# A change to a kernel

A Trainium2 kernel in raw Bass. Each change is traced through the code before it is run; then its result is given, and at the end why.

## The reference

~~~python
import numpy as np
import jax
import jax.numpy as jnp
def _softmax(x, axis=-1):
    return jax.nn.softmax(x, axis=axis)
def _gelu(x):
    return jax.nn.gelu(x, approximate=True)
def _silu(x):
    return jax.nn.silu(x)
def _sigmoid(x):
    return jax.nn.sigmoid(x)
def _layernorm(x, axis=-1, eps=1e-05):
    m = jnp.mean(x, axis=axis, keepdims=True)
    v = jnp.var(x, axis=axis, keepdims=True)
    return (x - m) / jnp.sqrt(v + eps)
def _scatter_add(tgt, idx, src, axis=0):
    return tgt.at[idx].add(src)
def _segment_sum(src, seg, n):
    return jax.ops.segment_sum(src, seg, n)
kernel_name = 'mk_gnn_ffn_d1_gnn_r8_d2da37'
def setup_inputs(seed: int=0):
    np.random.seed(seed)
    _w = jnp.asarray
    def _rec_inputs():
        import jax
        import jax.numpy as jnp
        _gk = jax.random.key(seed)
        x = -0.0003713 + 1 * jax.random.normal(jax.random.fold_in(_gk, 1), (6250, 256), jnp.float32)
        src = jax.random.randint(jax.random.fold_in(_gk, 2), (200000,), 0, 6250, jnp.int32)
        dst = jnp.minimum((6250 * jax.random.uniform(jax.random.fold_in(_gk, 3), (200000,)) ** 2.0).astype(jnp.int32), 49999)
        _o = jnp.argsort(dst, stable=True)
        src = src[_o]
        dst = dst[_o]
        return (x, src, dst)
    x, src, dst = _rec_inputs()
    def _L0_gnn_setup():
        import jax, jax.numpy as jnp
        import numpy as np
        N_NODES = 6250
        def _gcn_norm(edge_index, num_nodes):
            src, dst = (edge_index[0], edge_index[1])
            loop = jnp.arange(num_nodes, dtype=src.dtype)
            src = jnp.concatenate([src, loop])
            dst = jnp.concatenate([dst, loop])
            deg = jax.ops.segment_sum(jnp.ones_like(dst, dtype=jnp.float32), dst, num_segments=num_nodes)
            dinv = jax.lax.rsqrt(deg)
            norm = dinv[src] * dinv[dst]
            return (src, dst, norm)
        def _gcn_conv(x, W, b, src, dst, norm, num_nodes):
            h = x @ W
            msg = h[src] * norm[:, None]
            agg = jax.ops.segment_sum(msg, dst, num_segments=num_nodes)
            return agg + b
        key = jax.random.key(seed)
        ks = jax.random.split(key, 8)
        in_dim, hidden_dim, out_dim = (256, 256, 256)
        x = jax.random.normal(ks[0], (N_NODES, in_dim), dtype=jnp.float32)
        edge_index = jax.random.randint(ks[1], (2, 200000), 0, N_NODES, dtype=jnp.int32)
        def glorot(k, fan_in, fan_out):
            s = jnp.sqrt(6.0 / (fan_in + fan_out)).astype(jnp.float32)
            return jax.random.uniform(k, (fan_in, fan_out), jnp.float32, -s, s)
        return {'x': x, 'W1': glorot(ks[2], in_dim, hidden_dim), 'b1': jnp.zeros((hidden_dim,), jnp.float32), 'W2': glorot(ks[3], hidden_dim, hidden_dim), 'b2': jnp.zeros((hidden_dim,), jnp.float32), 'W3': glorot(ks[4], hidden_dim, out_dim), 'b3': jnp.zeros((out_dim,), jnp.float32), 'edge_index': edge_index}
    _L0_gnn_all = _L0_gnn_setup()
    _L0_gnn_in = {k: v for k, v in _L0_gnn_all.items() if k in ('W1', 'b1', 'W2', 'b2', 'W3', 'b3')}
    del _L0_gnn_all
    def _L0_ffn_setup():
        import jax, jax.numpy as jnp
        import numpy as np
        B, S, D = (8, 512, 256)
        H = 4 * D
        CAPACITY = 0.5
        key = jax.random.key(seed)
        ks = jax.random.split(key, 6)
        x = jax.random.normal(ks[0], (B, S, D), dtype=jnp.float32)
        attention_mask = jnp.zeros((B, 1, 1, S), dtype=jnp.float32)
        wr = jax.random.normal(ks[1], (D, 1), dtype=jnp.float32) * 0.02
        br = jnp.zeros((1,), dtype=jnp.float32)
        w1 = jax.random.normal(ks[2], (D, H), dtype=jnp.float32) * 0.02
        b1 = jnp.zeros((H,), dtype=jnp.float32)
        w2 = jax.random.normal(ks[3], (H, D), dtype=jnp.float32) * 0.02
        b2 = jnp.zeros((D,), dtype=jnp.float32)
        return {'x': x, 'attention_mask': attention_mask, 'wr': wr, 'br': br, 'w1': w1, 'b1': b1, 'w2': w2, 'b2': b2}
    _L0_ffn_all = _L0_ffn_setup()
    _L0_ffn_in = {k: v for k, v in _L0_ffn_all.items() if k in ('attention_mask', 'wr', 'br', 'w1', 'b1', 'w2', 'b2')}
    del _L0_ffn_all
    return {'x': x, 'src': src, 'dst': dst, 'L0_gnn_W1': _L0_gnn_in['W1'], 'L0_gnn_b1': _L0_gnn_in['b1'], 'L0_gnn_W2': _L0_gnn_in['W2'], 'L0_gnn_b2': _L0_gnn_in['b2'], 'L0_gnn_W3': _L0_gnn_in['W3'], 'L0_gnn_b3': _L0_gnn_in['b3'], 'L0_ffn_attention_mask': _L0_ffn_in['attention_mask'], 'L0_ffn_wr': _L0_ffn_in['wr'], 'L0_ffn_br': _L0_ffn_in['br'], 'L0_ffn_w1': _L0_ffn_in['w1'], 'L0_ffn_b1': _L0_ffn_in['b1'], 'L0_ffn_w2': _L0_ffn_in['w2'], 'L0_ffn_b2': _L0_ffn_in['b2']}
def reference(x, src, dst, L0_gnn_W1, L0_gnn_b1, L0_gnn_W2, L0_gnn_b2, L0_gnn_W3, L0_gnn_b3, L0_ffn_attention_mask, L0_ffn_wr, L0_ffn_br, L0_ffn_w1, L0_ffn_b1, L0_ffn_w2, L0_ffn_b2):
    import jax
    import jax.numpy as jnp
    def _L0_gnn_ref(x, W1, b1, W2, b2, W3, b3, edge_index):
        import jax, jax.numpy as jnp
        import numpy as np
        N_NODES = 6250
        def _gcn_norm(edge_index, num_nodes):
            src, dst = (edge_index[0], edge_index[1])
            loop = jnp.arange(num_nodes, dtype=src.dtype)
            src = jnp.concatenate([src, loop])
            dst = jnp.concatenate([dst, loop])
            deg = jax.ops.segment_sum(jnp.ones_like(dst, dtype=jnp.float32), dst, num_segments=num_nodes)
            dinv = jax.lax.rsqrt(deg)
            norm = dinv[src] * dinv[dst]
            return (src, dst, norm)
        def _gcn_conv(x, W, b, src, dst, norm, num_nodes):
            h = x @ W
            msg = h[src] * norm[:, None]
            agg = jax.ops.segment_sum(msg, dst, num_segments=num_nodes)
            return agg + b
        num_nodes = x.shape[0]
        src, dst, norm = _gcn_norm(edge_index, num_nodes)
        h = jax.nn.relu(_gcn_conv(x, W1, b1, src, dst, norm, num_nodes))
        h = jax.nn.relu(_gcn_conv(h, W2, b2, src, dst, norm, num_nodes))
        return _gcn_conv(h, W3, b3, src, dst, norm, num_nodes)
    def _L0_ffn_ref(x, attention_mask, wr, br, w1, b1, w2, b2):
        import jax, jax.numpy as jnp
        import numpy as np
        B, S, D = (8, 512, 256)
        H = 4 * D
        CAPACITY = 0.5
        b, s, d = x.shape
        weights = (jnp.einsum('bsd,do->bso', x, wr) + br)[..., 0]
        k = max(1, int(CAPACITY * s))
        kk = k - 1 if k > 1 else 1
        _, idx = jax.lax.top_k(weights, k)
        sel_idx = idx[:, :kk]
        sel = jnp.take_along_axis(x, sel_idx[:, :, None], axis=1)
        h = jax.nn.gelu(jnp.einsum('bkd,dh->bkh', sel, w1) + b1)
        y = jnp.einsum('bkh,hd->bkd', h, w2) + b2
        w_sel = jnp.take_along_axis(weights, sel_idx, axis=1)
        y = y * w_sel[..., None]
        batch_idx = jnp.arange(b)[:, None]
        processed = jnp.zeros_like(x).at[batch_idx, sel_idx].set(y)
        return processed + x
    edge_index = jnp.stack([src, dst])
    x = x + _L0_gnn_ref(_layernorm(x, axis=-1), L0_gnn_W1, L0_gnn_b1, L0_gnn_W2, L0_gnn_b2, L0_gnn_W3, L0_gnn_b3, edge_index)
    x = x + _L0_ffn_ref(_layernorm(x, axis=-1)[None], L0_ffn_attention_mask, L0_ffn_wr, L0_ffn_br, L0_ffn_w1, L0_ffn_b1, L0_ffn_w2, L0_ffn_b2)[0]
    return x
_drawn_inputs = setup_inputs
def setup_inputs(seed=0):
    import zlib
    import numpy as np
    out = dict(_drawn_inputs(seed))
    spreads = {'L0_gnn_b1': (0.0, 0.288),
     'L0_gnn_b2': (0.0, 0.1),
     'L0_gnn_b3': (0.0, 0.1),
     'L0_ffn_b1': (0.0, 0.8),
     'L0_ffn_b2': (0.0, 0.733)}
    factors = {'L0_gnn_W1': 7.881, 'L0_ffn_wr': 3.912, 'L0_ffn_w1': 4.614, 'L0_ffn_w2': 4.286}
    for name, (base, spread) in spreads.items():
        noise = np.random.default_rng([zlib.crc32(name.encode()), seed]).standard_normal(out[name].shape)
        drawn = base * np.exp(spread * noise) if base else spread * noise
        out[name] = jnp.asarray(drawn.astype(out[name].dtype))
    for name, factor in factors.items():
        out[name] = (out[name] * factor).astype(out[name].dtype)
    return out
~~~

## The kernel

This version passes the check below. Parts that the changes do not touch are left out, as marked.

~~~python
from contextlib import ExitStack
import math
import numpy as np
import concourse.bass as bass
from concourse import mybir
ALU = mybir.AluOpType
ACT = mybir.ActivationFunctionType
AX = mybir.AxisListType
F32 = mybir.dt.float32
F16 = mybir.dt.float16
I32 = mybir.dt.int32
RED = bass.bass_isa.ReduceOp
P = 128
D = 256
HALVES = D // P
N = 6250
TILES = -(-N // P)
NP = TILES * P
LAST = N - (TILES - 1) * P
E = 200000
EJ = 13
ET = P * EJ
ETILES = -(-E // P)
W = 8
WC = W * TILES
WINDOWS = NP // W
WCOLS = -(-WINDOWS // P)
WTAIL = WINDOWS - (WCOLS - 1) * P
BLK = 448
BLOCKS = NP // BLK
PAIRS = BLOCKS // 2
PAIR_TILES = 2 * BLK // P
MIDDLE = PAIR_TILES // 2
PAIR_W = 2 * W
BW = BLK // PAIR_W
BWIN = BLK // W
HW = P // W // 2
# ... lines 38 to 44 stand in the diff
MARGIN = 3.9
HID = 4 * D
HM = HID // P
KEEP = max(1, int(0.5 * N)) - 1
ASCALE = 0.25
EPS = 1e-5
BN = 6
EARLY = 4
LAG = 2
PIECES = (0, 1, 3, 7, 14, 21, 28, 35, 42)
def quota(w):
    reach = [math.sqrt(min(d, N) / N) for d in (w * W, w * W + W)]
    n = E * (reach[1] - reach[0])
    return max(1, math.ceil((n + MARGIN * math.sqrt(n)) / P))
QUOTA = [quota(w) for w in range(WINDOWS)]
CH = -(-sum(QUOTA) // P)
QUOTA[-1] += CH * P - sum(QUOTA)
STEPS = CH * P
FIRST = [sum(QUOTA[:w]) for w in range(WINDOWS + 1)]
WINDOW_OF = [w for w in range(WINDOWS) for _ in range(QUOTA[w])]
RUNS = [(w, next((v for v in range(w, WINDOWS) if QUOTA[v] != QUOTA[w]), WINDOWS))
        for w in range(WINDOWS) if w == 0 or QUOTA[w] != QUOTA[w - 1]]
def build(nc, x, dst_rows, edges, gw, gb, wr, br, w1, b1, w2, b2, out):
    ctx = ExitStack()
    with ctx:
        def sb(name, shape, dt):
            return ctx.enter_context(nc.sbuf_tensor(name, shape, dt))
        def sem(name):
            return ctx.enter_context(nc.semaphore(name))
        adj = nc.dram_tensor("adj", (BLOCKS, P, TILES * BLK), F16, kind="Internal").ap()
        dinv_dram = nc.dram_tensor("dinv_dram", (TILES, P), F32, kind="Internal").ap()
        turned_xn = nc.dram_tensor("turned_xn", (PAIRS, P, 2 * BLK * HALVES), F32, kind="Internal").ap()
        big_a = sb("big_a", [P, TILES * D], F32)
# ... lines 78 to 84 stand in the diff
        dinv_col = root_col[:, PAIR_TILES:PAIR_TILES + TILES]
        ident = sb("ident", [P, P], F32)
        ones = sb("ones", [P, P], F32)
        ones16 = sb("ones16", [P, P], F16)
        peaks = sb("peaks", [P, TILES], F32)
        route = sb("route", [P, TILES], F32)
        gw_sb = sb("gw_sb", [P, 3, HALVES, D], F32)
        gb_sb = sb("gb_sb", [P, 3, HALVES], F32)
        b2_b, b1_sb, br_b = sb("b2_b", [P, D], F32), sb("b1_sb", [P, HM], F32), sb("br_b", [P, 1], F32)
        wr_b = sb("wr_b", [P, D], F32)
        small = sb("small", [P, 16], F32)
        smalli = sb("smalli", [P, 8], I32)
        hh = big_a[:].bitcast(F16).rearrange("p (q n) -> p q n", q=2)
        blocks16 = [big_a[:].bitcast(F16)[:, 0:TILES * BLK].rearrange("p (s d) -> p s d", s=TILES),
                    big_b[:].rearrange("p (s d) -> p s d", s=TILES)]
        chunk = big_b[:].rearrange("p (c k d) -> p c k d", c=CHUNKS, k=KC)
        build_adjacency(nc, sem, dst_rows, edges, x, adj, big_a, big_b, row_space, root_col, feat_all, ident, ones, ones16,
                        gw, gb, wr, br, b1, b2, gw_sb, gb_sb, b1_sb, wr_b, br_b, b2_b, small, blocks16)
        for l in range(3):
            layer(nc, sem, l, adj, feat, hh, chunk, row_space, dinv_row, dinv_col, gw_sb, gb_sb, small, smalli, peaks, ident,
                  dinv_dram, x, wr_b, route, turned_xn)
        finish(nc, sem, feat, big_a, big_b, ones, small, smalli, route, turned_xn, br_b, w1, b1_sb, w2, b2_b, out)
def build_adjacency(nc, sem, dst_rows, edges, x, adj, big_a, big_b, row_space, root_col, feat_all, ident, ones, ones16,
                    gw, gb, wr, br, b1, b2, gw_sb, gb_sb, b1_sb, wr_b, br_b, b2_b, small, blocks16):
    with ExitStack() as ctx:
        def sb(name, shape, dt):
            return ctx.enter_context(nc.sbuf_tensor(name, shape, dt))
        def ps(name, shape, dt):
            return ctx.enter_context(nc.psum_tensor(name, shape, dt))
        def carve(area, at, n):
            at[0] += n
            return area[:, at[0] - n:at[0]]
        at_a, at_b, at_r = [0], [0], [0]
        rows = carve(big_a, at_a, ET)
        larger = carve(big_a, at_a, EJ * WINDOWS // 2).bitcast(F16).rearrange("p (j w) -> p j w", j=EJ)
        window_i = carve(big_a, at_a, STEPS).bitcast(I32)
        iota_i = carve(big_a, at_a, WC).bitcast(I32)
        thr_i = carve(big_a, at_a, WINDOWS).bitcast(I32)
        later = big_b[:].bitcast(F32)
        offset_i = carve(later, at_b, STEPS).bitcast(I32)
        offset_f = carve(later, at_b, STEPS)
        spans = [(c, k) for c in range(CH) for k in range(WINDOW_OF[c * P] // P, WINDOW_OF[c * P + P - 1] // P + 1)]
        pick = carve(later, at_b, len(spans) * P).rearrange("p (i s) -> p i s", s=P)
        thr16 = carve(later, at_b, WINDOWS // 2).bitcast(F16)
        lo_row = carve(later, at_b, WINDOWS + 1)
        quota_row = carve(later, at_b, WINDOWS)
        window_f = carve(big_a, at_a, STEPS)
        gathered = feat_all[:, LAG + TILES - CH:LAG + TILES, :]
        found_rows = carve(later, at_b, WCOLS * P).rearrange("p (k e) -> p k e", k=WCOLS)
        running = sb("running", [P, P], F32)
        first_j, per_tile = sb("first_j", [P, EJ], F32), sb("per_tile", [P, EJ], F32)
        before = sb("before", [1, P], F32)
        carry = sb("carry", [P, 1], F32)
        col_i, col_f, thr_col = sb("col_i", [P, WCOLS], I32), sb("col_f", [P, WCOLS], F32), sb("thr_col", [P, WCOLS], F32)
        tile_i, inside, low = sb("tile_i", [P, WCOLS], I32), sb("inside", [P, WCOLS], F32), sb("low", [P, WCOLS], F32)
        step_i, step_w = sb("step_i", [P, CH], I32), sb("step_w", [P, CH], F32)
        part_i = sb("part_i", [P, 1], I32)
        part_f = sb("part_f", [P, 1], F32)
        order = sb("order", [P, 1], F32)
        rounds_f, rounds_i = sb("rounds_f", [1, 4], F32), sb("rounds_i", [1, 2], I32)
        rest = sb("rest", [P, WINDOWS], F32)
        hi_i = sb("hi_i", [P, 2, P], I32)
        key_f, slo_f = sb("key_f", [P, 2, P], F32), sb("slo_f", [P, 2, P], F32)
        more = sb("more", [P, 8], F32)
# ... lines 149 to 158 stand in the diff
        root_pair = sb("root_pair", [P, 2 * BLK], F32)
        moments = sb("moments", [P, 4], F32)
        junk = sb("junk", [P, D], F32)
        total, minus_mean, spread_of, rstd = (moments[:, i:i + 1] for i in range(4))
# ... lines 163 to 169 stand in the diff
        c_init, c_pool, c_dve, weights_in, first_in, rows_in = (sem(n) for n in (
            "c_init", "c_pool", "c_dve", "weights_in", "first_weights_in", "rows_in"))
        p_carry, p_tiles, p_steps, p_order, p_sum, low_out = (sem(n) for n in (
            "p_carry", "p_tiles", "p_steps", "p_order", "p_colsum", "low_out"))
        row_in = [sem(f"row_in{k}") for k in range(WCOLS)]
        pair_in = [sem(f"pair_in{c}") for c in range(CH)]
        chunk_f, chunk_t = sem("chunk_unpacked"), sem("chunk_turned")
        hot, used, evac, deg, degout, free, over, passed = (sem(n) for n in (
            "hot", "used", "evac", "deg", "degout", "free", "over", "passed"))
        stored, x_early, x_late, x_tail, cols, cols_out = (sem(n) for n in (
            "stored", "x_early", "x_late", "x_tail", "cols", "cols_out"))
        moment, l_root, l_cent, l_rec, l_n, l_t, l_o, l_mm, l_h = (sem(n) for n in (
            "moment", "l_root", "l_centred", "l_reciprocal", "l_normed", "l_turned", "l_stationary", "l_product", "l_h"))
        more_step, more_in, more_ready, more_sum, more_out = (sem(n) for n in (
            "more_step", "more_in", "more_hot", "more_sum", "more_out"))
        pw = [ps(f"pw{i}", [P, 2, 512], F32) for i in range(2)]
        pd, pc, px, ph = (ps(n, [P, 512], F32) for n in ("degrees", "roots_by_node", "turned_x", "product"))
        chunk_ps = pc[:, 256:512].rearrange("p (r s) -> p r s", r=2)
        by_rows = pw[0][:, 0, :]
        counted = pw[0][:, 1, 0:WCOLS]
        offsets = pw[0][:, 1, 64:64 + CH]
        own_window = pw[0][:, 1, 128:128 + CH]
        colsum = px
        disorder = pc[:, 200:201]
# ... lines 194 to 200 stand in the diff
                def done(ins, name=None):
                    steps["all"] += 1
                    if name:
                        steps[name] = steps["all"]
                    ins.then_inc(c_dve, 1)
                    dve.wait_ge(c_dve, steps["all"])
                done(dve.memset(ones[:], 1.0))
                done(dve.memset(zeros16[:], 0.0))
                done(dve.memset(ones16[:], 1.0), "ones")
                dve.wait_ge(c_pool, 2)
                done(dve.tensor_copy(thr16, thr_i))
                done(dve.tensor_copy(col_f[:], col_i[:]))
                done(dve.tensor_scalar(thr_col[:], col_f[:], float(W), None, ALU.mult))
                dve.wait_ge(rows_in, 16)
                done(dve.tensor_reduce(per_tile[:], rows.rearrange("p (j e) -> p j e", j=EJ), AX.X, ALU.max))
                done(dve.tensor_tensor_scan(first_j[:], per_tile[:], per_tile[:], -1.0, ALU.max, ALU.max), "row ends")
                dve.wait_ge(c_init, 2)
                done(dve.tensor_copy(diagonal[:], ident[:, 0:W]))
                done(dve.memset(before[:, 0:1], -1.0))
                dve.wait_ge(p_carry, 1)
                done(dve.tensor_tensor_scan(before[:, 1:P], by_rows[0:1, 0:P - 1], ident[0:1, 1:P], -1.0, ALU.max,
                                            ALU.max), "before")
                dve.wait_ge(p_carry, 2)
                done(dve.tensor_copy(carry[:], by_rows[:, 128:129]))
                done(dve.tensor_scalar(per_tile[:], first_j[:], carry[:], None, ALU.max))
                for j in range(EJ):
                    done(dve.tensor_scalar(larger[:, j, :], thr16, per_tile[:, j:j + 1], None, ALU.is_gt),
                         f"larger {j}")
                dve.wait_ge(c_pool, TABLES)
                done(dve.tensor_copy(window_f[0:1], window_i[0:1]))
                done(dve.tensor_copy(offset_f[0:1], offset_i[0:1]), "rows of steps")
                dve.wait_ge(p_tiles, 1)
                done(dve.tensor_copy(tile_i[:], counted), "tile of each window")
                falls = larger[:].rearrange("p j w -> p (j w)").bitcast(F32)[:, 0:ET - 1]
                done(dve.tensor_tensor(falls, rows[:, 0:ET - 1], rows[:, 1:ET], ALU.is_gt))
                done(dve.tensor_reduce(order[:], falls, AX.X, ALU.max))
                done(dve.tensor_tensor(carry[:], carry[:], rows[:, 0:1], ALU.is_gt))
                done(dve.tensor_tensor(order[:], order[:], carry[:], ALU.max), "order")
                dve.wait_ge(first_in, 16)
                done(dve.scalar_tensor_tensor(absw[:], gw_sb[:, 0], -1.0, gw_sb[:, 0], ALU.mult, ALU.max), "magnitudes")
                for i, (c, k) in enumerate(spans):
# ... lines 242 to 248 stand in the diff
                    dve.wait_ge(row_in[k], 16)
                    done(dve.tensor_tensor_scan(running[0:n], found_rows[0:n, k], found_rows[0:n, k], -1.0, ALU.max, ALU.max))
                    done(dve.tensor_scalar(running[0:n], running[0:n], thr_col[0:n, k:k + 1], 0.0, ALU.is_lt, ALU.add,
                                           accum_out=inside[0:n, k:k + 1]))
                done(dve.scalar_tensor_tensor(low[:], counted, float(P), inside[:], ALU.mult, ALU.add), "low")
                dve.wait_ge(p_steps, 1)
                done(dve.tensor_scalar(step_i[:], offsets, float(E), None, ALU.min), "edge of each step")
                done(dve.tensor_scalar(step_w[:], own_window, float(W), None, ALU.mult))
                def unpack(c):
                    par = c % 2
                    pairs = gathered[:, c, :].bitcast(I32).rearrange("p (e i) -> p i e", i=2)
                    dve.wait_ge(pair_in[c], 16)
                    if c >= 2:
                        dve.wait_ge(chunk_t, c - 1)
                    done(dve.tensor_scalar(hi_i[:, par], pairs[:, 1], 7, None, ALU.arith_shift_right))
                    done(dve.tensor_scalar(key_f[:, par], pairs[:, 0], step_w[:, c:c + 1], float(TILES), ALU.subtract,
                                           ALU.mult))
                    done(dve.tensor_tensor(key_f[:, par], key_f[:, par], hi_i[:, par], ALU.add))
                    done(dve.scalar_tensor_tensor(slo_f[:, par], hi_i[:, par], float(-P), pairs[:, 1], ALU.mult, ALU.add),
                         f"unpacked {c}")
                def settle(c):
                    s = slice(c * P, c * P + P)
                    dve.wait_ge(chunk_t, c + 1)
                    done(dve.tensor_copy(key[:, s], chunk_ps[:, 0]))
                    done(dve.tensor_copy(slo[:, s], chunk_ps[:, 1]), f"settled {c}")
# ... lines 274 to 286 stand in the diff
                    done(dve.memset(lo_row[:, WINDOWS:WINDOWS + 1], float(E)))
                    done(dve.tensor_copy(part_f[:], part_i[:]))
                    done(dve.tensor_tensor(rest[:], lo_row[:, 1:WINDOWS + 1], lo_row[:, 0:WINDOWS], ALU.subtract))
                    done(dve.tensor_tensor(rest[:], rest[:], quota_row, ALU.subtract))
                    done(dve.tensor_reduce(rounds_f[:, 0:1], rest[0:1], AX.X, ALU.max))
                    done(dve.tensor_scalar(rounds_f[:, 0:1], rounds_f[:, 0:1], 0.0, float(P - 1), ALU.max, ALU.add))
                    done(dve.tensor_copy(rounds_i[:, 0:1], rounds_f[:, 0:1]))
                    done(dve.tensor_scalar(rounds_i[:, 0:1], rounds_i[:, 0:1], 7, None, ALU.arith_shift_right))
                    done(dve.tensor_copy(rounds_f[:, 0:1], rounds_i[:, 0:1]))
                    dve.wait_ge(p_order, 1)
                    done(dve.tensor_scalar(rounds_f[:, 1:2], disorder[0:1], 0.0, float(ETILES), ALU.is_gt, ALU.mult))
                    done(dve.tensor_tensor(rounds_f[:, 0:1], rounds_f[:, 0:1], rounds_f[:, 1:2], ALU.max))
                    done(dve.tensor_scalar(rounds_f[:, 1:2], rounds_f[:, 0:1], 1.0, float(BWIN - 1), ALU.min, ALU.mult))
                    done(dve.tensor_scalar(rounds_f[:, 1:2], rounds_f[:, 1:2], 1.0, None, ALU.add))
                    done(dve.tensor_scalar(rounds_f[:, 0:1], rounds_f[:, 0:1], 1.0, None, ALU.max))
                    done(dve.tensor_copy(rounds_i[:], rounds_f[:, 0:2]))
                    done(dve.tensor_tensor(rest[:], lo_row[:, 0:WINDOWS], quota_row, ALU.add))
                    done(dve.tensor_scalar(rest[:], rest[:], part_f[:], None, ALU.add), "rounds")
                dve.wait_ge(p_sum, 1)
                done(dve.tensor_reduce(small[:, 1:2], colsum[:, 0:D], AX.X, ALU.max))
                done(dve.tensor_scalar(small[:, 1:2], small[:, 1:2], 1.01 * D ** 0.5, None, ALU.mult), "bound")
                unpack(0)
                unpack(1)
                settle(0)
                j = 0
                for g in range(TILES):
                    for u in range(HW * 2):
                        w = g * HW * 2 + u
# ... lines 315 to 322 stand in the diff
                        if w == HW:
                            count_rounds()
                    dve.wait_ge(l_root, g + 1)
                    dve.reciprocal(rstd, rstd).then_inc(l_rec, 1)
                dve.wait_ge(weights_in, 144)
            @block.tensor
            def _(pe):
                def turn_chunk(c):
                    pe.wait_ge(c_dve, steps[f"unpacked {c}"])
                    if c:
                        pe.wait_ge(c_dve, steps[f"settled {c - 1}"])
                    pe.transpose(chunk_ps[:, 0], key_f[:, c % 2], ident[:])
                    pe.transpose(chunk_ps[:, 1], slo_f[:, c % 2], ident[:]).then_inc(chunk_t, 1)
                def window(w):
                    v, h = w // 2, w % 2
                    bank = pw[v % 2][:, h, 0:WC]
                    group, u = w // (2 * HW), w % (2 * HW)
                    if h == 0 and v >= 2:
                        pe.wait_ge(evac, v - 1)
                    pe.matmul(bank.rearrange("p (d s) -> p s d", s=TILES)[:, group, :],
# ... lines 343 to 352 stand in the diff
                def overflow(b, again, inner, n):
                    if b:
                        pe.wait_ge(degout, b)
                    if b > 1:
                        pe.wait_ge(cols_out, b // 2)
                    with pe.Fori(0, again):
                        with pe.Fori(0, inner):
                            pe.reg_add(n, n, 1)
                            pe.wait_ge(more_ready, pe.snap(n))
                            pe.sem_inc(passed, 1)
                            pe.matmul(pd[:, 0:WC], more_hot[:, WC:WC + P], more_hot[:, 0:WC], start=True,
                                      stop=True, skip_group_check=True).then_inc(more_sum, 1)
                def by_node():
                    for i in range(PAIR_TILES):
                        mm = pe.matmul(pd[:, i:i + 1], root_pair[:, i * P:(i + 1) * P], ident[:, 0:1], start=True,
                                       stop=True, skip_group_check=True)
                    mm.then_inc(cols, 1)
                def turn(g):
                    pe.wait_ge(l_n, g + 1)
                    for f in range(HALVES):
                        mm = pe.transpose(px[:, f * P:(f + 1) * P], normed[:, f * P:(f + 1) * P], ident[:])
                    mm.then_inc(l_t, 1)
                def product(g):
                    pe.wait_ge(l_o, g + 1)
                    pe.wait_ge(l_h, g + 1)
                    for f in range(HALVES):
                        mm = pe.matmul(ph[:, 0:D], turned[:, f * P:(f + 1) * P], gw_sb[:, 0, f, :], start=f == 0,
                                       stop=f == HALVES - 1)
                    mm.then_inc(l_mm, 1)
                def degrees(b, k0):
                    if k0 == 0:
                        pe.wait_ge(evac, b * BW + BW)
                        pe.wait_ge(over, b + 1)
                        if b:
                            pe.wait_ge(degout, b)
                    for k in range(k0 * KC, k0 * KC + KC):
                        mm = pe.matmul(pd[:, 0:BLK], ones16[:], blocks16[b % 2][:, k, :], start=k == 0, stop=k == TILES - 1,
                                       skip_group_check=True)
                    mm.then_inc(deg, 1)
                pe.wait_ge(c_init, 2)
                pe.wait_ge(c_dve, steps["row ends"])
                pe.matmul(by_rows[0:1, 0:P], first_j[:, EJ - 1:EJ], ident[:], start=True, stop=True).then_inc(p_carry, 1)
                pe.wait_ge(c_dve, steps["before"])
                pe.matmul(by_rows[:, P:P + 1], before[:], ones[0:1, 0:1], start=True, stop=True).then_inc(p_carry, 1)
                pe.matmul(counted, zeros16[:, 0:P], zeros16[:, 0:WCOLS], start=True, stop=False, skip_group_check=True)
                for j in range(EJ):
                    pe.wait_ge(c_dve, steps[f"larger {j}"])
                    for k in range(WCOLS):
                        n = P if k < WCOLS - 1 else WTAIL
                        mm = pe.matmul(counted[0:n, k:k + 1], larger[:, j, k * P:k * P + n], ones16[:, 0:1], start=False,
                                       stop=j == EJ - 1, skip_group_check=True)
                mm.then_inc(p_tiles, 1)
                pe.wait_ge(c_dve, steps["order"])
                pe.matmul(disorder, ones[:], order[:], start=True, stop=True, skip_group_check=True).then_inc(p_order, 1)
                pe.wait_ge(c_dve, steps["magnitudes"])
                for f in range(HALVES):
                    mm = pe.matmul(colsum[:, 0:D], ones[:], absw[:, f], start=f == 0, stop=f == HALVES - 1)
                mm.then_inc(p_sum, 1)
                pe.wait_ge(c_dve, steps["low"])
                for c in range(CH):
                    s = slice(c * P, c * P + P)
                    pe.matmul(own_window[:, c:c + 1], window_f[0:1, s], ones[0:1, 0:1], start=True, stop=True,
                              skip_group_check=True)
                    pe.matmul(offsets[:, c:c + 1], offset_f[0:1, s], ones[0:1, 0:1], start=True, stop=False,
                              skip_group_check=True)
                    mine = [(i, k) for i, (e, k) in enumerate(spans) if e == c]
                    for i, k in mine:
                        mm = pe.matmul(offsets[:, c:c + 1], pick[:, i], low[:, k:k + 1], start=False, stop=i == mine[-1][0],
                                       skip_group_check=True)
                mm.then_inc(p_steps, 1)
                turn_chunk(0)
                turn_chunk(1)
                again, inner, n = (pe.alloc_register(r) for r in ("rounds_left", "windows_left", "windows_summed"))
                pe.reg_mov(n, 0)
                pe.matmul(ph[:, 0:D], zeros16[:, 0:P], zeros16[:], start=True, stop=True).then_inc(l_mm, 1)
                pe.wait_ge(c_pool, TABLES + 5)
                for half in range(2 * TILES):
                    g, b, at = half // 2, half // BHALVES, half % BHALVES
                    for w in range(half * HW, half * HW + HW):
                        window(w)
# ... lines 433 to 454 left out
            def _(act):
# ... lines 456 to 483 left out
                def out_windows(half, between):
                    g = half // 2
                    for u in range(HG):
# ... lines 487 to 490 left out
                        act.wait_ge(used, FIRST[2 * v + 2])
                        act.activation(blocks16[b % 2][:, :, at * PAIR_W:at * PAIR_W + PAIR_W]
                                       .rearrange("p s (h d) -> p s h d", h=2),
                                       pw[v % 2][:, :, 0:WC].rearrange("p h (d s) -> p s h d", s=TILES), ACT.Copy,
# ... lines 495 to 504 left out
                def overflow():
                    with act.Fori(0, again):
                        with act.Fori(0, inner):
# ... lines 508 to 510 left out
                            act.activation(more_sums[:], pd[:, 0:WC].rearrange("p (d s) -> p s d", s=TILES), ACT.Copy,
# ... lines 512 to 533 left out
            def _(pool):
# ... lines 535 to 540 left out
                pool.iota(iota_i, pattern=[[1, WC]], base=0, channel_multiplier=0).then_inc(c_pool, 1)
                for a, b in RUNS:
                    q = QUOTA[a]
                    s = slice(FIRST[a], FIRST[b])
# ... lines 545 to 558 left out
                pool.wait_ge(c_dve, steps["tile of each window"])
# ... lines 560 to 573 left out
                def each(ins):
                    ins.then_inc(more_step, 1)
# ... lines 576 to 579 left out
                for b in range(BLOCKS):
                    blk = blocks16[b % 2]
                    each(pool.memset(start_of, 0.0))
                    with pool.Fori(0, again):
                        each(pool.memset(base_of, float(b * BWIN * WC)))
                        with pool.Fori(0, inner) as u:
# ... lines 586 to 600 left out
                            each(pool.tensor_scalar(more_hot[:, 0:WC], iota16[:], node, None, ALU.is_equal))
                            each(pool.tensor_scalar(more_hot[:, WC:WC + P], iota16[:, 0:P], low_part, None, ALU.is_equal))
# ... lines 603 to 608 left out
                            each(pool.tensor_scalar(base_of, base_of, float(WC), None, ALU.add))
# ... lines 610 to 612 left out
            def _(sp):
# ... lines 614 to 622 left out
                with nc.allow_non_contiguous_dma(reason="small vectors"):
                    sp.dma_start(b1_sb[:], b1.rearrange("(m p) -> p m", p=P)).then_inc(s, 16)
                    sp.dma_start(wr_b[:], wr.rearrange("d o -> o d").broadcast_to([P, D])).then_inc(s, 16)
                sp.dma_start(br_b[:], br.rearrange("(o d) -> o d", o=1).broadcast_to([P, 1])).then_inc(s, 16)
                sp.dma_start(b2_b[:], b2.rearrange("(o d) -> o d", o=1).broadcast_to([P, D])).then_inc(s, 16)
# ... lines 628 to 660 left out
                sp.dma_start(lo_row[:, 0:WINDOWS], lo_dram.rearrange("(o k) p -> o (k p)", o=1)[:, 0:WINDOWS]
                             .broadcast_to([P, WINDOWS])).then_inc(low_out, 16)
# ... lines 663 to 666 left out
def layer(nc, sem, l, adj, feat, hh, chunk, row_space, dinv_row, dinv_col, gw_sb, gb_sb, small, smalli, peaks, ident,
          dinv_dram, x, wr_b, route, turned_xn):
    last = l == 2
    with ExitStack() as ctx:
        def sb(name, shape):
            return ctx.enter_context(nc.sbuf_tensor(f"{name}{l}", shape, F32))
# ... lines 673 to 689 left out
        if last:
            xp = [ps(f"turn{i}_") for i in range(2)]
            junk = row_space[:, NP + 2 * BLK * HALVES:NP + 2 * BLK * HALVES + D]
# ... lines 693 to 695 left out
            xt = row_space[:, NP:NP + HALVES * PAIR_TILES * P].rearrange("p (f n) -> p f n", f=HALVES)
            x_in, x_pad, own, root, n_t, n_o, n_st, x_free = (sem(n) for n in (
                "x_in", "x_pad", "own", "root", "xn_turned", "xn_out", "xn_stored", "xt_free"))
        OWN = 4 * PAIR_TILES + 3
        with nc.Block() as block:
            @block.sync
            def _(sp):
# ... lines 703 to 719 left out
                if l == 0:
# ... lines 721 to 723 left out
                    sp.dma_start(dinv_row, dinv_dram.rearrange("(o t) p -> o (t p)", o=1).broadcast_to([P, NP])).then_inc(d_row, 16)
# ... lines 725 to 744 left out
            def _(pe):
# ... lines 746 to 777 left out
                def turn_xn(p):
                    pe.wait_ge(own, p * OWN + 3 * PAIR_TILES + 2 + 1)
# ... lines 780 to 807 left out
            def _(dve):
# ... lines 809 to 838 left out
                else:
                    for i, t0 in enumerate(PIECES):
                        dve.wait_ge(m_hi, i + 1)
                        s = slice(t0 * D, (PIECES + (TILES,))[i + 1] * D)
                        dve.scalar_tensor_tensor(hh[:, 1, s], h32[:, s], scale, hh[:, 0, s], ALU.mult,
                                                 ALU.subtract).then_inc(m_lo, 1)
                if last:
                    dve.sem_inc(own, 1)
# ... lines 847 to 862 left out
                def next_x(p):
# ... lines 864 to 871 left out
                    for i in range(PAIR_TILES):
                        t = p * PAIR_TILES + i if isinstance(p, int) else dve.snap(p * PAIR_TILES + i)
                        dve.bn_stats(stats[:, i, :], feat[:, bass.ds(t, 1), :].rearrange("p o d -> p (o d)")).then_inc(own, 1)
                    dve.wait_ge(own, p * OWN + PAIR_TILES + base)
                    dve.sem_inc(a_passed, 1)
                    for i in range(PAIR_TILES):
                        dve.bn_aggr(aggr[:, i, :], stats[:, i, :]).then_inc(own, 1)
                    dve.wait_ge(own, p * OWN + 2 * PAIR_TILES + base)
                    dve.tensor_scalar(rstd[:], aggr[:, :, 1], EPS, None, ALU.add).then_inc(own, 1)
                    dve.wait_ge(root, p + 1)
                    dve.reciprocal(rstd[:], rstd[:]).then_inc(own, 1)
                    dve.wait_ge(own, p * OWN + 2 * PAIR_TILES + 2 + base)
                    dve.wait_ge(n_t, p * PAIR_TILES + 1)
                    for i in range(PAIR_TILES):
                        t = p * PAIR_TILES + i if isinstance(p, int) else dve.snap(p * PAIR_TILES + i)
                        dve.tensor_scalar(xn[:, i], feat[:, bass.ds(t, 1), :].rearrange("p o d -> p (o d)"),
                                          aggr[:, i, 0:1], rstd[:, i:i + 1], ALU.subtract, ALU.mult).then_inc(own, 1)
                    for i in range(PAIR_TILES):
                        t = p * PAIR_TILES + i if isinstance(p, int) else dve.snap(p * PAIR_TILES + i)
                        dve.wait_ge(own, p * OWN + 3 * PAIR_TILES + 2 + i + base)
                        dve.scalar_tensor_tensor(junk, xn[:, i], 1.0, wr_b[:], ALU.mult, ALU.mult,
                                                 accum_out=route[:, bass.ds(t, 1)]).then_inc(own, 1)
                    seven = feat[:, bass.ds(p * PAIR_TILES, PAIR_TILES), :]
                    dve.tensor_tensor(seven, seven, xn[:], ALU.add).then_inc(own, 1)
                    dve.wait_ge(own, p * OWN + OWN + base)
# ... lines 897 to 908 left out
            def _(act):
# ... lines 910 to 923 left out
                else:
                    for i, t0 in enumerate(PIECES):
                        s = slice(t0 * D, (PIECES + (TILES,))[i + 1] * D)
# ... lines 927 to 934 left out
                def root_of(p):
                    act.wait_ge(own, p * OWN + 2 * PAIR_TILES + 1 + 1)
# ... lines 937 to 968 left out
def finish(nc, sem, nodes, big_a, big_b, ones, small, smalli, route, turned_xn, br_b, w1, b1_sb, w2, b2_b, out):
    with ExitStack() as ctx:
        def sb(name, shape, dt=F32):
            return ctx.enter_context(nc.sbuf_tensor(name, shape, dt))
# ... lines 973 to 992 left out
        with nc.Block() as block:
# ... lines 994 to 1020 left out
            def _(dve):
                def done(ins, name=None):
                    steps["all"] += 1
                    if name:
                        steps[name] = steps["all"]
                    ins.then_inc(s_v, 1)
                    dve.wait_ge(s_v, steps["all"])
# ... lines 1028 to 1034 left out
                for r in range(32):
                    if r == 0:
                        ins = dve.tensor_scalar(flags[:], score[:], 0.0, 0.0, ALU.is_ge, ALU.add, accum_out=part)
                    else:
                        done(dve.tensor_scalar(tried, bound, 1 << (31 - r), None, ALU.bitwise_xor))
                        ins = dve.tensor_scalar(flags[:], score[:], tried.bitcast(F32), 0.0, ALU.is_ge, ALU.add,
                                                accum_out=part)
                    ins.then_inc(s_part, 1)
# ... lines 1043 to 1049 left out
                done(dve.tensor_scalar(tie[:], score[:], edge, None, ALU.is_equal), "ties")
# ... lines 1051 to 1150 left out
~~~

## The check

Each version is built for the chip and then run in the instruction-level simulator with its race detector on. The run must end, and the outputs must be finite and agree with the reference within bounds. A version can fail by a data race, a semaphore race, a deadlock, NaN or inf, wrong values, a read of memory that it has not written, or a refusal by the build. The simulator fills memory that was never written with NaN and refuses most reads of bytes that still belong to an earlier tile. The race detector takes semaphore waits and drains, with what follows from them, as order. Queue order serves between TensorE's matmuls and transposes, except in the row-tile case below; on another engine it does not order a compute instruction's write after an earlier compute instruction's read, whatever the distance. It also counts as data races, when nothing orders them, two engines on one PSUM bank and 32-partition quadrant, reads included; two matmuls from different row tiles of one tiling mode into one bank and quadrant; and two Pool instructions in which different Q7 cores both read or both write the same 16 partitions, the cores being counted from each operand's start partition. A wait on an engine's compute instruction covers its earlier compute instructions. Most reads of SBUF or PSUM bytes last written under another tensor's name are refused, padding included.

## Change 1, to the kernel above

~~~diff
--- before.py
+++ after.py
@@ -38,7 +38,8 @@
 HG = HW // 2
 HALF = HG * PAIR_W
 BHALVES = BLK // HALF
-RING = 6
+RING = 3
+TOGETHER = 4
 KC = 7
 CHUNKS = TILES // KC
 PAD = 8191
@@ -78,7 +79,7 @@
         big_b = sb("big_b", [P, TILES * BLK], F16)
         feat_all = sb("feat", [P, LAG + TILES, D], F32)
         feat = feat_all[:, LAG:LAG + TILES, :]
-        row_space = sb("row_space", [P, max(STEPS + STEPS // 2 + RING * (WC + P) + (PAIR_TILES + 2) * D,
+        row_space = sb("row_space", [P, max(STEPS + RING * TOGETHER * (WC + P) // 2 + (PAIR_TILES + 2) * D,
                                             NP + 2 * BLK * HALVES + D)], F32)
         dinv_row = row_space[:, 0:NP]
         root_col = sb("root_col", [P, PAIR_TILES + TILES], F32)
@@ -149,10 +150,12 @@
         more_i = sb("more_i", [P, 4], I32)
         more_hot = sb("more_hot", [P, WC + P], F16)
         more_sums = sb("more_sums", [P, TILES, W], F16)
-        key = carve(row_space, at_r, STEPS)
+        key = carve(row_space, at_r, STEPS // 2).bitcast(F16)
         slo = carve(row_space, at_r, STEPS // 2).bitcast(F16)
-        ohi = carve(row_space, at_r, RING * WC).bitcast(F16).rearrange("p (r i n) -> p r i n", r=RING, i=2)
-        olo = carve(row_space, at_r, RING * P).bitcast(F16).rearrange("p (r n i) -> p r n i", r=RING, i=2)
+        ohi = carve(row_space, at_r, RING * TOGETHER * WC // 2).bitcast(F16).rearrange("p (r n i) -> p r n i", r=RING,
+                                                                                       i=TOGETHER)
+        olo = carve(row_space, at_r, RING * TOGETHER * P // 2).bitcast(F16).rearrange("p (r n i) -> p r n i", r=RING,
+                                                                                      i=TOGETHER)
         xs = carve(row_space, at_r, PAIR_TILES * D).rearrange("p (t d) -> p t d", t=PAIR_TILES)
         normed = carve(row_space, at_r, D)
         turned = carve(row_space, at_r, D)
@@ -163,7 +166,7 @@
         eps_sb = sb("eps", [P, 1], F32)
         absw = sb("absw", [P, HALVES, D], F32)
         iota16 = sb("iota16", [P, WC], F16)
-        iota_two = sb("iota_two", [P, P, 2], F16)
+        iota_many = sb("iota_many", [P, WC, TOGETHER], F16)
         diagonal = sb("diagonal", [P, W], F16)
         zeros16 = sb("zeros16", [P, D], F16)
         place = sb("place", [P, 2 * P - W], F16)
@@ -194,7 +197,7 @@
         TABLES = 3 + 2 * len(RUNS)
         steps = {"all": 0}
         def pairs_done(window):
-            return (FIRST[window + 1] - 1) // 2 + 1
+            return (FIRST[window + 1] - 1) // TOGETHER + 1
         with nc.Block() as block:
             @block.vector
             def _(dve):
@@ -242,7 +245,7 @@
                     done(dve.tensor_scalar(pick[:, i, :], window_i[:, c * P:c * P + P], col_f[:, k:k + 1], None,
                                            ALU.is_equal))
                 done(dve.tensor_copy(iota16[:], iota_i))
-                done(dve.tensor_copy(iota_two[:], iota_i[:, 0:P].unsqueeze(2).broadcast_to([P, P, 2])))
+                done(dve.tensor_copy(iota_many[:], iota_i[:, 0:WC].unsqueeze(2).broadcast_to([P, WC, TOGETHER])))
                 done(dve.memset(inside[:], 0.0))
                 for k in range(WCOLS):
                     n = P if k < WCOLS - 1 else WTAIL
@@ -274,13 +277,12 @@
                 def one_hots(j):
                     r = j % RING
                     if j >= RING:
-                        dve.wait_ge(used, 2 * (j - RING + 1))
-                    dve.tensor_tensor(olo[:, r], iota_two[:], slo[:, 2 * j:2 * j + 2].unsqueeze(1).broadcast_to([P, P, 2]),
-                                      ALU.is_equal)
-                    for i in range(2):
-                        s = 2 * j + i
-                        ins = dve.tensor_scalar(ohi[:, r, i], iota16[:], key[:, s:s + 1], None, ALU.is_equal)
-                    ins.then_inc(hot, 1)
+                        dve.wait_ge(used, TOGETHER * (j - RING + 1))
+                    own = slice(TOGETHER * j, TOGETHER * (j + 1))
+                    dve.tensor_tensor(olo[:, r], iota_many[:, 0:P],
+                                      slo[:, own].unsqueeze(1).broadcast_to([P, P, TOGETHER]), ALU.is_equal)
+                    dve.tensor_tensor(ohi[:, r], iota_many[:], key[:, own].unsqueeze(1).broadcast_to([P, WC, TOGETHER]),
+                                      ALU.is_equal).then_inc(hot, 1)
                 def count_rounds():
                     dve.wait_ge(low_out, 32)
                     dve.wait_ge(c_pool, TABLES + 6 + len(RUNS))
@@ -315,8 +317,8 @@
                         while j < pairs_done(w):
                             one_hots(j)
                             j += 1
-                            if j % (P // 2) == 0 and j < STEPS // 2:
-                                c = 2 * j // P
+                            if j % (P // TOGETHER) == 0 and j < STEPS // TOGETHER:
+                                c = TOGETHER * j // P
                                 settle(c)
                                 if c + 1 < CH:
                                     unpack(c + 1)
@@ -343,10 +345,10 @@
                               place[:, P - W - u * W:2 * P - W - u * W], diagonal[:], start=True, stop=False,
                               skip_group_check=True)
                     for s in range(FIRST[w], FIRST[w + 1]):
-                        j, i = s // 2, s % 2
+                        j, i = s // TOGETHER, s % TOGETHER
                         if i == 0 or s == FIRST[w]:
                             pe.wait_ge(hot, j + 1)
-                        pe.matmul(bank, olo[:, j % RING, :, i], ohi[:, j % RING, i], start=False,
+                        pe.matmul(bank, olo[:, j % RING, :, i], ohi[:, j % RING, :, i], start=False,
                                   stop=s == FIRST[w + 1] - 1, skip_group_check=True).then_inc(used, 1)
                         if s % P == P - 1 and s // P + 2 < CH:
                             turn_chunk(s // P + 2)
~~~

### Trace

1. The diff, hunk by hunk.
- Constants: `RING` goes from 6 to 3, and `TOGETHER = 4` is new.
- `row_space`: a new size formula.
- Carves: `key` becomes F16 in STEPS/2 words. `ohi` and `olo` become `[P, 3, n, 4]`.
- `iota_two` becomes `iota_many` `[P, WC, 4]`.
- `pairs_done` divides by 4.
- The iota copy writes `iota_many`.
- `one_hots` becomes two `tensor_tensor` instructions, with a new value in its wait on `used`.
- The chunk trigger uses P//4 and STEPS//4.
- PE indexes by s//4 and s%4, and reads `ohi` with a stride.

2. Numbers: TILES=49, WC=392, WINDOWS=784, PAIR_TILES=7. From `quota`, the last 467 or so windows take 2 steps, about 187 take 3, about 61 take 4, and the first 69 take about 560 together. STEPS is therefore near 2304 and CH near 18.

3. Does the carve fit `row_space`? `key` and `slo` take STEPS words together. `ohi` takes 3*4*392/2 = 2352 and `olo` takes 768, so 3120, which equals `RING * TOGETHER * (WC + P) // 2`. `xs`, `normed` and `turned` take 9*256 = 2304. The total is about 7728, and the other arm of the max is 6272+1792+256 = 8320. It fits, and the F16 bitcasts have whole words.

4. SBUF total in bytes.
- Outer: 50176 + 43904 + 52224 + 33280 for the four large tensors. With root_col, ident, ones, ones16, peaks, route, the weights, biases and small tensors this gives about 189828.
- Local: about 21180, with `iota_many` at 3136, `root_pair` at 3584 and `rest` at 3136.
- The sum is about 211008, plus roughly 500 of rounding to 32 bytes. The Trainium skill's SBUF page gives about 208 KiB usable, which is 212992. `row_space` shrank by about 2240 and `iota_many` grew by 2624, so the net growth is 384 bytes. It fits, narrowly.

5. Ring reuse. Group j overwrites slot j%3, last held by group j-3, whose last step is s=4(j-3)+3. `used` is then 4(j-2), and the wait is `TOGETHER * (j - RING + 1)` = 4(j-2). First trip with a wait: j=3 waits for 4, so steps 0..3 have been read. Middle: j=100 waits for 392, which is groups 0..97. Last: j=575 waits for 2292, which is groups 0..572. Each is exact, and `used` rises only on PE matmuls, which complete in order.

6. Is `olo` covered by `hot`? Only the `ohi` instruction increments. The check says that a wait on an engine's compute instruction covers its earlier compute instructions, so PE's `wait_ge(hot, j + 1)` covers both.

7. Window edges. `pairs_done(w)` is (FIRST[w+1]-1)//4+1, which contains step FIRST[w+1]-1. A group may carry up to three steps of the next window. Those were settled, since 128 is a multiple of 4 and a group never straddles a chunk. A window starting at i=2 waits through `s == FIRST[w]`. The final count is STEPS//4, with nothing left over.

8. Chunk handshake. After group 31, j=32 gives c=1, and `settle(1)` waits for `chunk_t` 2, posted before the windows start. `unpack(2)` then waits for `chunk_t` 1. PE after s=127 calls `turn_chunk(2)`, which waits for unpacked 2 and settled 1. DVE reaches both, since group 31 needs only `used` 116. At j=64, `settle(2)` needs that turn; group 63 needed `used` 244, which is past s=127. No cycle forms. At j=STEPS//4 the guard stops.

9. Could the smaller group count block DVE at `l_root`? At the end of tile g, all groups through its last window have been issued, and PE needs no more. The ring still holds 12 steps, so depth is unchanged.

10. Operands. `iota_many[:, 0:P]` is `[P,128,4]`, and `slo[:, own].unsqueeze(1)` broadcasts to the same shape. The `ohi` form is `[P,392,4]` on both sides. All start at partition 0 in SBUF. PE reads at 8-byte steps stay inside one row, and the output is 392 columns of one bank. `iota_many` is written from `iota_i` under `done`, beside `iota16`, before any group; values up to 391 are exact in F16.

11. What values does F16 `key` hold? It is (dst - step_w)*49 + hi. In a window this is 0..391, exact. A step running a few windows ahead gives some hundreds or a few thousand. F16 rounds above 2048, but no such value falls below 392, so no false match arises.

12. What of the padding? `step_i` is clamped by `float(E)`, and windows 782 and 783 have no nodes, yet `quota` gives them at least one step, and `QUOTA[-1]` takes the surplus. Their steps read 128 pairs from edge E on, all padding. `PAD = 8191` is the printed pad value; the lines that fill the pairs are left out. If dst is 8191 and step_w is 6264, the key is 1927*49 + hi, at least 94423. In window 781 it is 1943*49 + hi, at least 95207.

13. `key_f` and `chunk_ps` are F32 and hold such a key. `settle` does `tensor_copy(key[:, s], chunk_ps[:, 0])`, now with F16 as its output. The largest finite F16 is 65504, so the copy overflows to inf. Before the change `key` was F32 and finite. The comparison of inf with the iota gives 0, so the sums stay right; the inf exists only on the way. `slo` for a pad is at most 127, which is finite.

14. Could the padding be smaller? A dst within a window could give a key in 0..391, so the pad dst must lie outside, and 8191 is the only such constant printed. The Trainium skill does not say whether a narrowing write saturates.

15. Weighing. Slots, semaphores, chunk turns, space and shapes close. The remaining fault is the F16 overflow of padded keys in the last chunk, met on every schedule if the pad dst is 8191 and the copy does not saturate. The forecast is an inf on the way. A pass remains possible if that inf is tolerated, since it compares unequal and changes no output.

Verdict before the run: it produces NaN or inf (chance of passing: 46 in 100).

### Result

The version produced NaN or inf.

~~~text
NonfiniteError: row_space has 40376 nonfinite elements, 20.1171875%
~~~

## Trying a fix

Step 13 found it. The message's 40376 is 392 * 103 and 20.1171875% is 103/512: of the 512 values in `key[:, own]`, 103 are infinite, each broadcast over `WC` = 392 columns. Keys need a bound before the F16 write in `settle`; only 0..391 may match.

~~~diff
--- before.py
+++ after.py
@@ -273,5 +273,5 @@
                     s = slice(c * P, c * P + P)
                     dve.wait_ge(chunk_t, c + 1)
-                    done(dve.tensor_copy(key[:, s], chunk_ps[:, 0]))
+                    done(dve.tensor_scalar(key[:, s], chunk_ps[:, 0], float(WC), -1.0, ALU.min, ALU.max))
                     done(dve.tensor_copy(slo[:, s], chunk_ps[:, 1]), f"settled {c}")
                 def one_hots(j):
~~~

The `min` bounds padding keys to 392 and the `max` bounds any negative key to -1; both are exact in F16 and outside 0..391, so no false match arises and valid keys stay unchanged. One instruction replaces one under `done`, so the semaphore counts and the space stay the same. The ring waits and the group edges closed in the trace. What remains is a second fault in later stages that the first one hid, which seems unlikely. Chance of passing: 88 in 100.

The patched version passed the check.

The run confirms that the bounded keys pass the whole check; the patched version was not run on a chip. The patch removes what the check refuses: infinities are no longer made, and `key` stays F16 as the change wanted. It only quiets the check in one sense: an infinite key and a key of 392 both compare unequal to 0..391, so the one-hots should be the same with and without the patch. It adds no order and gives up nothing of the change. The run does not test the lower bound of -1.0 on its own. The `slo` copy needs no bound, since a pad gives at most 127 there.

## Why change 1 failed

The deciding rule is the check's: a nonfinite operand of a DVE comparison like this one fails the run, even where the comparison that reads it would discard it. It comes from the check and the message. Before the change `key` was F32, which holds the padded values.

On a chip the comparison with 0..391 should give 0 whether the copy yields inf or saturates, so only the checker appears to object; that was not run.

The trace in hindsight. Steps 12 and 13 decided it and hold: the padded key, then the narrowing to F16 in `settle`. Step 12 rested on left-out lines for the pad fill, and the share of nonfinite keys in one group fits it. The result settles the doubt of step 14, whether the copy saturates: in the simulator it does not. It also settles step 15's doubt whether an inf that compares unequal is tolerated: it is refused. The patched version passed with the same carves, ring waits and chunk turns, which bears out steps 3 to 10 in the simulator.

To carry over. When a buffer is narrowed to F16, compute the value of its padding and sentinel entries as well as the useful range, and compare the largest with 65504, even where a later comparison would discard it.
